# A change to a kernel

A Trainium2 kernel in raw Bass. Each change is traced through the code before it is run; then its result is given, and at the end why.

## The inputs

From the reference program:

~~~python
kernel_name = 'mk_prb_d1_jaxref_r8_0a79ff'
_drawn_inputs = setup_inputs
def setup_inputs(seed: int=0):
    np.random.seed(seed)
    _w = jnp.asarray
    def _L0_attn_setup():
        import jax, jax.numpy as jnp
        import numpy as np
        D_MODEL = 128
        N_HEADS = 16
        D_HEAD = 64
        LAMBDA_INIT = 0.8
        key = jax.random.key(seed)
        ks = jax.random.split(key, 6)
        B, S = (2, 256)
        std = 0.02
        x = jax.random.normal(ks[0], (B, S, D_MODEL), dtype=jnp.float32)
        Wq = jax.random.normal(ks[1], (D_MODEL, 2 * N_HEADS * D_HEAD), dtype=jnp.float32) * std
        Wk = jax.random.normal(ks[2], (D_MODEL, 2 * N_HEADS * D_HEAD), dtype=jnp.float32) * std
        Wv = jax.random.normal(ks[3], (D_MODEL, 2 * N_HEADS * D_HEAD), dtype=jnp.float32) * std
        Wo = jax.random.normal(ks[4], (N_HEADS * D_HEAD, D_MODEL), dtype=jnp.float32) * std
        lq1 = jnp.zeros((D_HEAD,), dtype=jnp.float32)
        lk1 = jnp.zeros((D_HEAD,), dtype=jnp.float32)
        lq2 = jnp.zeros((D_HEAD,), dtype=jnp.float32)
        lk2 = jnp.zeros((D_HEAD,), dtype=jnp.float32)
        return {'x': x, 'Wq': Wq, 'Wk': Wk, 'Wv': Wv, 'Wo': Wo, 'lq1': lq1, 'lk1': lk1, 'lq2': lq2, 'lk2': lk2}
    _L0_attn_in = _L0_attn_setup()
    def _L0_ffn_setup():
        import jax, jax.numpy as jnp
        import numpy as np
        T, Z, D_DIM = (8, 256, 128)
        N_EXP, P_SLOT, H = (64, 32, 128)
        LN_EPS = 1e-05
        key = jax.random.key(seed)
        k = jax.random.split(key, 5)
        s = 0.02
        return {'x': jax.random.normal(k[0], (T, Z, D_DIM), dtype=jnp.float32), 'phi_w': jax.random.normal(k[1], (N_EXP * P_SLOT, D_DIM), dtype=jnp.float32) * s, 'phi_b': jax.random.normal(k[2], (N_EXP * P_SLOT,), dtype=jnp.float32) * s, 'expert_w': jax.random.normal(k[3], (N_EXP, D_DIM, H), dtype=jnp.float32) * s, 'expert_b': jax.random.normal(k[4], (N_EXP, H), dtype=jnp.float32) * s}
    _L0_ffn_in = _L0_ffn_setup()
    _d = {'L0_attn_x': _L0_attn_in['x'], 'L0_attn_Wq': _L0_attn_in['Wq'], 'L0_attn_Wk': _L0_attn_in['Wk'], 'L0_attn_Wv': _L0_attn_in['Wv'], 'L0_attn_Wo': _L0_attn_in['Wo'], 'L0_attn_lq1': _L0_attn_in['lq1'], 'L0_attn_lk1': _L0_attn_in['lk1'], 'L0_attn_lq2': _L0_attn_in['lq2'], 'L0_attn_lk2': _L0_attn_in['lk2'], 'L0_ffn_phi_w': _L0_ffn_in['phi_w'], 'L0_ffn_phi_b': _L0_ffn_in['phi_b'], 'L0_ffn_expert_w': _L0_ffn_in['expert_w'], 'L0_ffn_expert_b': _L0_ffn_in['expert_b']}
    _x0 = _d['L0_attn_x']
    _d['L0_attn_x'] = jax.random.normal(jax.random.fold_in(jax.random.key(seed), 1), (16, 256, 128), dtype=_x0.dtype)
    del _x0
    return _d
def setup_inputs(seed=0):
    import zlib
    import numpy as np
    out = dict(_drawn_inputs(seed))
    spreads = {'L0_attn_lq1': (0.0, 2.0),
     'L0_attn_lk1': (0.0, 2.0),
     'L0_attn_lq2': (0.0, 0.8),
     'L0_attn_lk2': (0.0, 0.8)}
    factors = {'L0_attn_Wq': 8.0,
     'L0_attn_Wk': 8.0,
     'L0_attn_Wv': 8.0,
     'L0_attn_Wo': 8.0,
     'L0_ffn_phi_b': 64.0,
     'L0_ffn_phi_w': 8.0,
     'L0_ffn_expert_w': 8.0,
     'L0_ffn_expert_b': 55.394}
    for name, (base, spread) in spreads.items():
        noise = np.random.default_rng([zlib.crc32(name.encode()), seed]).standard_normal(out[name].shape)
        drawn = base * np.exp(spread * noise) if base else spread * noise
        out[name] = jnp.asarray(drawn.astype(out[name].dtype))
    for name, factor in factors.items():
        out[name] = (out[name] * factor).astype(out[name].dtype)
    return out
~~~

## The kernel

This version passes the check below. Parts that the changes do not touch are left out, as marked.

~~~python
from contextlib import ExitStack
import numpy as np
import concourse.bass as bass
from concourse import mybir
from concourse.alu_op_type import AluOpType as ALU
F32 = mybir.dt.float32
F32R = mybir.dt.float32r
BF16 = mybir.dt.bfloat16
ACT = mybir.ActivationFunctionType
AX = mybir.AxisListType
P = 128
NB, S, D = 16, 256, 128
NT = NB * S
NTT = NT // P
DH = 64
NH = 16
NHH = 2 * NH
G = 4
NG = NHH // G
GV = G * DH
NPAIR = NB // 2
PT = 2 * S
NU = NG * NPAIR
NV = 2 * NU
NE, NP_, NS_ = 64, 32, 2048
NST = NS_ // P
BK = 512
EB = BK // NP_
LAMBDA_INIT = 0.8
OUT_SCALE = 1.0 - LAMBDA_INIT
# ... lines 31 to 33 left out
ITER = NTT
def wait(eng, sem, value):
    if isinstance(value, int) and value <= 0:
        return
    eng.wait_ge(sem, value)
def live(i, n):
    return not isinstance(i, int) or 0 <= i < n
def f32(ap):
    return ap.bitcast(F32)
def product3(pe, out, w_hi, w_lo, m_hi, m_lo, start=True, stop=True):
# ... lines 44 to 49 stand in the diff
        def sb(name, shape, dt=F32):
# ... lines 51 to 68 stand in the diff
        root = sb("root", [P, NTT])
        rstd = sb("rstd", [P, NTT])
        quot = sb("quot", [P, NTT])
        shift = sb("shift", [P, NTT])
# ... lines 73 to 142 stand in the diff
                nc.gpsimd.memset(t[:], 0.0).then_inc(s_const, 1)
# ... lines 144 to 148 left out
            nc.gpsimd.affine_select(out=mask[:], in_=mask[:], compare_op=ALU.is_ge, fill=MASKED, base=0,
                                    pattern=[[0, G], [-1, P]], channel_multiplier=1).then_inc(s_const, 1)
            nc.gpsimd.memset(env["o_acc"][:], 0.0)
# ... lines 152 to 203 stand in the diff
            nc.vector.tensor_tensor(lprod[:], lqk[:, 0:4:2, :], lqk[:, 1:4:2, :], ALU.mult).then_inc(lam_step, 1)
            dve.wait_ge(lam_step, 1)
            nc.vector.tensor_reduce(ldot[:], lprod[:], AX.X, ALU.add).then_inc(lam_step, 1)
# ... lines 207 to 213 left out
            nc.vector.tensor_scalar(quot[:], quot[:], 0.5, None, ALU.mult).then_inc(ln_step, 1)
            dve.wait_ge(ln_step, 5)
            nc.vector.reciprocal(rstd[:], quot[:]).then_inc(ln_step, 1)
# ... lines 217 to 250 stand in the diff
            for n, (kind, i) in enumerate(jobs):
                if n >= NBANK:
                    pe.wait_ge(hi_out, n - NBANK + 1)
# ... lines 254 to 261 stand in the diff
                mm.then_inc(job_done, 1)
            pe.wait_ge(loaded["phib"], 16)
            pe.transpose(ps_b[:, 0:NST], phib_rows[:], ident[0:NST, 0:NST]).then_inc(phib_done, 1)
def main_phase(nc, env):
    with ExitStack() as ctx:
        def sb(name, shape, dt=F32):
            return ctx.enter_context(nc.sbuf_tensor(name, shape, dt))
        def psum(name, banks):
# ... lines 270 to 279 stand in the diff
        e0 = [sb(f"e0{q}", [P, G, P]) for q in range(2)]
        e1 = [sb(f"e1{q}", [P, G, S]) for q in range(2)]
        pT = sb("pT", [P, 3, BK])
# ... lines 283 to 291 stand in the diff
        dsum = sb("dsum", [P, 4, EB])
# ... lines 293 to 303 stand in the diff
        odd_half = sem("odd_half")
        qk_dve, qk_act, v_out, lg_out, xt_out, t_out, o_hi, o_lo, wo_out = (
            sem(n) for n in ("qk_dve", "qk_act", "v_out", "lg_out", "xt_out", "t_out", "o_hi", "o_lo", "wo_out"))
        max_done, exp_done, inv_done, norm_done = (sem(n) for n in ("max_done", "exp_done", "inv_done", "norm_done"))
# ... lines 308 to 323 left out
            return it + (j - n) // 4, (j - n) % 4
# ... lines 325 to 342 stand in the diff
                if not live(unit, NU):
                    return
# ... lines 345 to 354 stand in the diff
                    wait(sp, lg_mm, 4 * (it + 1))
                if live(it + 1, NTT):
                    for h in range(2):
                        sp.dma_start(f32(fx[h][:]), f32(xT[h][:, bass.ds((it + 1) * P, P)])).then_inc(fx_in, 16)
# ... lines 359 to 388 stand in the diff
            def take_bank(b, by, count):
                if b in last_use:
                    wait(pe, *last_use[b])
                last_use[b] = (by, count)
                return ps_tu[:, b, :]
            def transposes(v, q, k):
# ... lines 395 to 399 left out
                for i in range(4):
                    if k == 2:
                        src = e1[q][:, slot_of(i), P:S]
# ... lines 403 to 449 left out
            def output(v, j, unit):
                b, q = j % 2, (j // 2) % 2
                if b == 0:
                    pe.wait_ge(v_out, 2 * (unit + 1))
                    wait(pe, o_lo, unit)
                pe.wait_ge(t_out, 3 * (v + 1))
                for part in range(3):
                    for i in range(G) if part == 2 else (2 * part, 2 * part + 1):
                        rows, cols = slice((i % 2) * DH, (i % 2 + 1) * DH), slice(i * DH, (i + 1) * DH)
                        if part < 2:
                            mm = pe.matmul(ps_o[rows, 0, b * S:(b + 1) * S], v_sb[q][:, 2 * b, cols],
                                           pT[:, part, (i % 2) * S:(i % 2 + 1) * S],
                                           start=(b == 0 and part == 0), stop=False, skip_group_check=True)
                        else:
                            mm = pe.matmul(ps_o[rows, 0, b * S + P:(b + 1) * S], v_sb[q][:, 2 * b + 1, cols],
                                           pT[:, 2, i * P:(i + 1) * P], start=False, stop=(i >= G - 2),
                                           skip_group_check=True)
# ... lines 467 to 496 stand in the diff
                    if live(v - 2, NV):
                        transposes(v - 2, j % 2, k)
# ... lines 499 to 505 stand in the diff
                    qk_part(1)
                    turn(2)
                    qk_part(2)
                    qk_part(3)
# ... lines 510 to 528 stand in the diff
                project(0, 0, 0, i, i % 2)
            run(pe, step)
        @block.scalar
        def _(act):
# ... lines 533 to 537 left out
            def softmax_exp(v, j):
# ... lines 539 to 541 left out
                for n, k in enumerate(SB):
                    act.wait_ge(max_done, 3 * v + n + 1)
                    heads, width = (G, P) if k == 0 else (2, S)
                    for i in range(heads):
                        h = i if k == 0 else 2 * (k - 1) + i
                        c = h if k == 0 else G + h
                        dst = e0[q][:, h, :] if k == 0 else e1[q][:, h, :]
                        ins = nc.scalar.activation(dst, ps_s[:, k, i * width:(i + 1) * width], ACT.Exp,
                                                   bias=neg_max[:, q, c:c + 1], accum_out=total[:, q, c:c + 1])
                    ins.then_inc(exp_done, 1)
            def take_v(unit, j, half):
                if live(unit, NU):
                    act.wait_ge(v_mm, 2 * unit + half + 1)
                    wait(act, av_mm, 2 * (unit - 1))
                    nc.scalar.activation(v_sb[(j // 2) % 2][:, 2 * half:2 * half + 2, :],
                                         ps_tu[:, BANKS[j][f"v{half}"], :].rearrange("p (t n) -> p t n", t=2),
                                         ACT.Copy).then_inc(v_out, 1)
# ... lines 559 to 565 stand in the diff
                    if live(unit - 2, NU):
                        act.wait_ge(av_mm, 2 * (unit - 1))
                        wait(act, wo_mm, unit - 2)
                        nc.scalar.activation(o_t[0][:], ps_o[:, 0, :], ACT.Copy).then_inc(o_hi, 1)
                    transposed_out(v - 2, j % 2, 0)
                    take_v(unit, j, 0)
                    transposed_out(v - 2, j % 2, 1)
                    take_v(unit, j, 1)
                    transposed_out(v - 2, j % 2, 2)
                else:
                    for k in range(3):
                        transposed_out(v - 2, j % 2, k)
                    if live(unit + 1, NU):
                        for i in (2, 3):
                            take_keys(unit + 1, (j // 2 + 1) % 2, i, BANKS[j][f"p{i}"])
                t, jj = back(it, j, 6)
                if live(t, NTT):
                    act.wait_ge(c_sub, 4 * t + jj + 1)
                    bank = bank_of(logit, t, jj)
                    nc.scalar.activation(bank, bank, ACT.Exp).then_inc(c_exp, 1)
                t, jj = back(it, j, 1)
                if live(t, NTT):
                    act.wait_ge(d_sub, 4 * t + jj + 1)
                    bank = bank_of(disp, t, jj)
# ... lines 590 to 595 stand in the diff
        @block.vector
        def _(dve):
            def carry_wait(c, j):
                nc.vector.memset(spare[:, 4 * c + j:4 * c + j + 1], 0.0)
# ... lines 600 to 672 left out
            def slot_sum(t):
                if live(t, NTT):
                    dve.wait_ge(c_bank, 3 * (t + 1))
                    wait(dve, c_sum, t)
                    carry_wait(3, 3)
# ... lines 678 to 687 stand in the diff
                    next_queries(it, j, 1)
                    dispatch_inverse(*back(it, j, 2))
                    slot_max(*back(it, j, 1))
                else:
# ... lines 692 to 698 left out
                    if live(unit - 2, NU):
                        dve.wait_ge(wo_mm, unit - 1)
                        wait(dve, wo_out, unit - 2)
                        o = o_acc[:, bass.ds(((unit - 2) % NPAIR) * PT, PT)]
# ... lines 703 to 708 stand in the diff
                    slot_sum(it - 2)
                if live(it, NTT):
# ... lines 711 to 715 left out
                take_queries(0, 0, i, i % 2)
# ... lines 717 to 731 stand in the diff
                                            gmax[:, jj, :].unsqueeze(2).to_broadcast([P, EB, NP_]),
                                            ALU.subtract).then_inc(d_sub, 1)
                if live(v - 1, NV):
                    q = (j + 1) % 2
                    pool.wait_ge(inv_done, v)
                    nc.gpsimd.tensor_tensor(e0[q][:], e0[q][:], inv[:, q, 0:G].unsqueeze(2)
                                            .to_broadcast([P, G, P]), ALU.mult)
                    nc.gpsimd.tensor_tensor(e1[q][:], e1[q][:], inv[:, q, G:2 * G].unsqueeze(2)
# ... lines 740 to 759 stand in the diff
                                            .to_broadcast([P, EB, NP_]), ALU.subtract).then_inc(c_sub, 1)
            run(pool, step)
def experts_phase(nc, env):
    with ExitStack() as ctx:
        def sb(name, shape, dt=F32):
            return ctx.enter_context(nc.sbuf_tensor(name, shape, dt))
        def sem(name):
            return ctx.enter_context(nc.semaphore(name))
# ... lines 768 to 771 left out
        stats = sb("stats2", [P, NST, 6])
        mv = sb("mv2", [P, NST, 2])
        var, root, quot, rstd, shift = (sb(n, [P, NST]) for n in ("var2", "root2", "quot2", "rstd2", "shift2"))
        ln_c = sb("ln_c", [P, NTT * NP_])
        lse = sb("lse", [P, NTT, P // NP_, NP_])
        ps = ctx.enter_context(nc.psum_tensor("ps_e", [P, 8, BK], F32))
# ... lines 778 to 909 left out
def combine_phase(nc, env):
    with ExitStack() as ctx:
        def sb(name, shape, dt=F32):
            return ctx.enter_context(nc.sbuf_tensor(name, shape, dt))
        def psum(name, banks):
            return ctx.enter_context(nc.psum_tensor(name, [P, banks, BK], F32))
        def sem(name):
            return ctx.enter_context(nc.semaphore(name))
# ... lines 918 to 931 left out
        ident, xT, phiT, lseT = env["ident"], env["xT"], env["phiT"], env["lseT"]
# ... lines 933 to 993 left out
        def _(dve):
# ... lines 995 to 1005 left out
            for n in range(NST * NPAIR):
# ... lines 1007 to 1013 left out
                if st == 11 and p > 0:
# ... lines 1015 to 1020 stand in the diff
            return ctx.enter_context(nc.sbuf_tensor(name, shape, dt))
# ... lines 1022 to 1030 stand in the diff
        env["xn"] = sb("xn", [P, NTT, D])
        env["xT"] = [sb(f"xT{h}", [P, NT], F32R) for h in range(2)]
        env["phiT"] = [sb(f"phiT{h}", [P, NS_], F32R) for h in range(2)]
        env["phibT"] = sb("phibT", [P, NST])
        env["o_acc"] = sb("o_acc", [P, NT])
# ... lines 1036 to 1043 stand in the diff
        combine_phase(nc, env)
# ... lines 1045 to 1059 left out
~~~

## The check

Each version is built for the chip and then run in the instruction-level simulator with its race detector on. The run must end, and the outputs must be finite and agree with the reference within bounds. A version can fail by a data race, a semaphore race, a deadlock, NaN or inf, wrong values, a read of memory that it has not written, or a refusal by the build. The simulator fills memory that was never written with NaN and refuses most reads of bytes that still belong to an earlier tile.

## Change 1, to the kernel above

~~~diff
--- before.py
+++ after.py
@@ -44,6 +44,46 @@
     pe.matmul(out, w_hi, m_hi, start=start, stop=False, skip_group_check=True)
     pe.matmul(out, w_hi, m_lo, start=False, stop=False, skip_group_check=True)
     return pe.matmul(out, w_lo, m_hi, start=False, stop=stop, skip_group_check=True)
+def group_view(w, g):
+    return w.rearrange("p (s k r e d) -> k e p s r d", s=2, r=2, e=2, d=DH)[g // 2, g % 2]
+def load_projections(eng, env, g):
+    raw = env["a_raw"][:].rearrange("p (n s r d) -> p n s r d", n=2, s=2, r=2)
+    for n, name in enumerate(("wq", "wk")):
+        eng.dma_start(raw[:, n], group_view(env[name], g)).then_inc(env["a_raw_in"], 16)
+def load_values(eng, env, g):
+    eng.dma_start(env["v_raw"][:].rearrange("p (s r d) -> p s r d", s=2, r=2),
+                  group_view(env["wv"], g)).then_inc(env["v_raw_in"], 16)
+def load_output(eng, env, g):
+    rows = env["wo"].rearrange("(k h r d) m -> k r h d m", h=2, r=2, d=DH)[g // 2, g % 2]
+    for h in range(2):
+        eng.dma_start(env["wo_raw"][h * DH:(h + 1) * DH, :], rows[h]).then_inc(env["wo_raw_in"], 16)
+def value_halves(env):
+    for n, scale in enumerate((OUT_SCALE, env["neg_lam"][:])):
+        cols = slice(n * P, (n + 1) * P)
+        yield scale, env["v_raw"][:, cols], [w[:, cols] for w in env["v_w"]]
+def projections_high(nc, act, env, g):
+    act.wait_ge(env["a_raw_in"], 32 * (g + 1))
+    nc.scalar.activation(env["a_w"][0][:], env["a_raw"][:], ACT.Copy).then_inc(env["a_hi"], 1)
+def projections_low(nc, dve, env, g):
+    dve.wait_ge(env["a_hi"], g + 1)
+    nc.vector.tensor_tensor(env["a_w"][1][:], env["a_raw"][:], f32(env["a_w"][0][:]), ALU.subtract
+                            ).then_inc(env["a_lo"], 1)
+def values_high(nc, act, env, g):
+    act.wait_ge(env["v_raw_in"], 16 * (g + 1))
+    for scale, src, dst in value_halves(env):
+        nc.scalar.activation(dst[0], src, ACT.Identity, scale=scale).then_inc(env["v_hi"], 1)
+def values_low(nc, dve, env, g):
+    for n, (scale, src, dst) in enumerate(value_halves(env)):
+        dve.wait_ge(env["v_hi"], 2 * g + n + 1)
+        nc.vector.scalar_tensor_tensor(out=dst[1], in0=src, scalar=scale, in1=f32(dst[0]), op0=ALU.mult,
+                                       op1=ALU.subtract).then_inc(env["v_lo"], 1)
+def output_high(nc, act, env, g):
+    act.wait_ge(env["wo_raw_in"], 32 * (g + 1))
+    nc.scalar.activation(env["wo_w"][0][:], env["wo_raw"][:], ACT.Copy).then_inc(env["wo_hi"], 1)
+def output_low(nc, dve, env, g):
+    dve.wait_ge(env["wo_hi"], g + 1)
+    nc.vector.tensor_tensor(env["wo_w"][1][:], env["wo_raw"][:], f32(env["wo_w"][0][:]), ALU.subtract
+                            ).then_inc(env["wo_lo"], 1)
 def setup_phase(nc, env):
     NBANK = 6
     with ExitStack() as ctx:
@@ -51,18 +91,12 @@
             return ctx.enter_context(nc.sbuf_tensor(name, shape, dt))
         def sem(name):
             return ctx.enter_context(nc.semaphore(name))
-        wq, wk, wv = (sb(n, [P, NHH * DH]) for n in ("wq", "wk", "wv"))
-        wo = sb("wo", [P, NG, D])
-        v_parts = [sb(f"v_part{h}", [P, NG * GV], F32R) for h in range(2)]
-        wo_parts = [sb(f"wo_part{h}", [P, NG, D], F32R) for h in range(2)]
         phi_w = sb("phi_w", [P, NST, D])
-        stage = sb("stage", [P, 4, 2, BK], F32R)
         lqk = sb("lqk", [P, 4, DH])
         lprod = sb("lprod", [P, 2, DH])
         ldot = sb("ldot", [P, 2])
         lexp = sb("lexp", [P, 2])
         lam = sb("lam", [P, 1])
-        neg_lam = sb("neg_lam", [P, 1])
         stats = sb("stats", [P, NTT, 6])
         mv = sb("mv", [P, NTT, 2])
         var = sb("var", [P, NTT])
@@ -73,70 +107,48 @@
         phib_rows = sb("phib_rows", [NST, P])
         ps = ctx.enter_context(nc.psum_tensor("ps_setup", [P, NBANK, BK], F32))
         ps_b = ctx.enter_context(nc.psum_tensor("ps_phib", [P, BK], F32))
-        loaded = {n: sem("loaded_" + n) for n in ("x", "phi", "wq", "wk", "wv", "wo", "l", "phib")}
+        x_loaded = [sem(f"x_loaded{c}") for c in range(4)]
+        loaded = {n: sem("loaded_" + n) for n in ("phi", "l", "phib")}
         s_const = sem("s_const")
         job_done = sem("job_done")
         hi_out = sem("hi_out")
         lo_out = sem("lo_out")
         ln_step = sem("ln_step")
         var_root = sem("var_root")
-        xn_ready = sem("xn_ready")
+        xn_dve, xn_act = sem("xn_dve"), sem("xn_act")
         lam_step = sem("lam_step")
         lam_exp = sem("lam_exp")
-        w_hi, w_lo = sem("w_hi"), sem("w_lo")
-        g_hi, g_lo = sem("g_hi"), sem("g_lo")
-        a_stored = [sem(f"a_stored{i}") for i in range(4)]
-        w_stored = sem("w_stored")
         phib_done = sem("phib_done")
         phib_out = sem("phib_out")
         ident, identb, mask = env["ident"], env["identb"], env["mask"]
-        xT, phiT = env["xT"], env["phiT"]
-        a_dram, v_dram, wo_dram, x_sb = env["a_dram"], env["v_dram"], env["wo_dram"], env["xn"]
+        xT, phiT, x_sb, neg_lam = env["xT"], env["phiT"], env["xn"], env["neg_lam"]
+        x_tiles = env["x"].rearrange("(t p) d -> p t d", p=P)
+        QT = NTT // 4
+        N_DVE = 5
         jobs = [("phi", i) for i in range(4)] + [("x", i) for i in range(8)]
-        AHEAD = 4
         def parts(kind, i):
             return [t[:, i * BK:(i + 1) * BK] for t in (phiT if kind == "phi" else xT)]
-        def group_weights(g):
-            k, e = g // 2, g % 2
-            for n, w in enumerate((wq, wk)):
-                src = w[:].rearrange("p (s k r e d) -> p k e s r d", s=2, r=2, e=2, d=DH)[:, k, e]
-                dst = [stage[:, g % 4, h, n * GV:(n + 1) * GV].rearrange("p (s r d) -> p s r d", s=2, r=2)
-                       for h in range(2)]
-                yield src, dst
-        def wv_quarters():
-            for half in range(2):
-                for r in range(2):
-                    src = wv[:].rearrange("p (s k h r d) -> p s r k h d", s=2, h=2, r=2, d=DH)[:, half, r]
-                    dst = [v[:].rearrange("p (k r s h d) -> p s r k h d", r=2, s=2, h=2, d=DH)[:, half, r]
-                           for v in v_parts]
-                    yield (OUT_SCALE if half == 0 else neg_lam[:]), src, dst
         block = ctx.enter_context(nc.Block())
         @block.sync
         def _(sp):
-            sp.dma_start(x_sb[:], env["x"].rearrange("(t p) d -> p t d", p=P)).then_inc(loaded["x"], 16)
+            for c in (0, 2):
+                sp.dma_start(x_sb[:, c * QT:(c + 1) * QT, :], x_tiles[:, c * QT:(c + 1) * QT, :]
+                             ).then_inc(x_loaded[c], 16)
+            sp.dma_start(phi_w[:], env["phi_w"].rearrange("(t p) d -> p t d", p=P)).then_inc(loaded["phi"], 16)
             for i, v in enumerate(("lq1", "lk1", "lq2", "lk2")):
                 sp.dma_start(lqk[:, i, :], env[v].partition_broadcast(P)).then_inc(loaded["l"], 16)
-            sp.dma_start(phi_w[:], env["phi_w"].rearrange("(t p) d -> p t d", p=P)).then_inc(loaded["phi"], 16)
-            sp.dma_start(wv[:], env["wv"]).then_inc(loaded["wv"], 16)
-            for h in range(2):
-                for r in range(2):
-                    sp.dma_start(wo[h * DH:(h + 1) * DH, r::2, :],
-                                 env["wo"].rearrange("(k h r d) m -> h r d k m", h=2, r=2, d=DH)[h, r]
-                                 ).then_inc(loaded["wo"], 16)
-            for i in range(NG):
-                sp.wait_ge(g_hi, 2 * (i + 1))
-                sp.wait_ge(g_lo, 2 * (i + 1))
-                sp.dma_start(a_dram[i].rearrange("h p n -> p h n"), f32(stage[:, i % 4])).then_inc(a_stored[i % 4], 16)
-                if i == 3:
-                    sp.wait_ge(w_hi, 5)
-                    sp.wait_ge(w_lo, 5)
+            load_output(sp, env, 0)
+            sp.dma_start(phib_rows[:], env["phi_b"].rearrange("(t p) -> t p", p=P)).then_inc(loaded["phib"], 16)
+            sp.dma_start(env["bias"][:], env["phi_b"].partition_broadcast(P)).then_inc(env["bias_in"], 16)
+            for q in range(2):
+                sp.wait_ge(hi_out, 4 + q + 1)
+                sp.wait_ge(lo_out, 4 + q + 1)
+                for h in range(2):
+                    sp.dma_start(f32(env["xs"][q][h][:]), f32(xT[h][:, q * PT:(q + 1) * PT])
+                                 ).then_inc(env["xs_in"][q], 16)
+                if q == 0:
                     for h in range(2):
-                        sp.dma_start(v_dram[:, h].rearrange("g p n -> p g n"),
-                                     f32(v_parts[h][:]).rearrange("p (g n) -> p g n", g=NG)).then_inc(w_stored, 16)
-                        sp.dma_start(wo_dram[:, h].rearrange("g p n -> p g n"), f32(wo_parts[h][:])).then_inc(w_stored, 16)
-            for q in range(4):
-                sp.wait_ge(a_stored[q], 16 * NG // 4)
-            sp.wait_ge(w_stored, 64)
+                        sp.dma_start(f32(env["fx"][h][:]), f32(xT[h][:, 0:P])).then_inc(env["fx_in"], 16)
         @block.gpsimd
         def _(pool):
             for t in (ident, identb):
@@ -152,52 +164,45 @@
             nc.gpsimd.memset(env["xt_acc"][:], 0.0)
         @block.scalar
         def _(act):
-            act.dma_start(wq[:], env["wq"]).then_inc(loaded["wq"], 16)
-            act.dma_start(wk[:], env["wk"]).then_inc(loaded["wk"], 16)
-            act.dma_start(phib_rows[:], env["phi_b"].rearrange("(t p) -> t p", p=P)).then_inc(loaded["phib"], 16)
+            for c in (1, 3):
+                act.dma_start(x_sb[:, c * QT:(c + 1) * QT, :], x_tiles[:, c * QT:(c + 1) * QT, :]
+                              ).then_inc(x_loaded[c], 16)
+            load_projections(act, env, 0)
+            load_values(act, env, 0)
             def take_hi(n):
                 act.wait_ge(job_done, n + 1)
                 nc.scalar.activation(parts(*jobs[n])[0], ps[:, n % NBANK, :], ACT.Copy).then_inc(hi_out, 1)
-            def take_group(g):
-                wait(act, a_stored[g % 4], 16 * (g // 4))
-                for src, dst in group_weights(g):
-                    nc.scalar.activation(dst[0], src, ACT.Copy).then_inc(g_hi, 1)
-            act.wait_ge(loaded["wq"], 16)
-            act.wait_ge(loaded["wk"], 16)
-            for g in range(4):
-                take_group(g)
-            for n in range(AHEAD):
-                take_hi(n)
             act.wait_ge(ln_step, 1)
             nc.scalar.activation(root[:], var[:], ACT.Sqrt).then_inc(var_root, 1)
             act.wait_ge(lam_step, 2)
             nc.scalar.activation(lexp[:], ldot[:], ACT.Exp).then_inc(lam_exp, 1)
+            for n in range(4):
+                take_hi(n)
+            projections_high(nc, act, env, 0)
             act.wait_ge(ln_step, 7)
-            for t in range(NTT // 2, NTT):
-                last = nc.scalar.activation(x_sb[:, t, :], x_sb[:, t, :], ACT.Identity, bias=shift[:, t:t + 1],
-                                            scale=rstd[:, t:t + 1])
-            last.then_inc(xn_ready, 1)
-            for n in range(AHEAD, len(jobs)):
+            for t in range(4 * N_DVE, NTT):
+                ins = nc.scalar.activation(x_sb[:, t, :], x_sb[:, t, :], ACT.Identity, bias=shift[:, t:t + 1],
+                                           scale=rstd[:, t:t + 1])
+                if t % 4 == 3:
+                    ins.then_inc(xn_act, 1)
+            for n in range(4, len(jobs)):
                 take_hi(n)
-                if jobs[n] == ("x", 3):
-                    act.wait_ge(loaded["wo"], 64)
-                    nc.scalar.activation(wo_parts[0][:], wo[:], ACT.Copy).then_inc(w_hi, 1)
-                    act.wait_ge(loaded["wv"], 16)
-                    act.wait_ge(lam_step, 4)
-                    for scale, src, dst in wv_quarters():
-                        nc.scalar.activation(dst[0], src, ACT.Identity, scale=scale).then_inc(w_hi, 1)
-            for g in range(4, NG):
-                take_group(g)
+            act.wait_ge(lam_step, 4)
+            values_high(nc, act, env, 0)
+            output_high(nc, act, env, 0)
             act.wait_ge(phib_done, 1)
             nc.scalar.activation(env["phibT"][:], ps_b[:, 0:NST], ACT.Copy).then_inc(phib_out, 1)
         @block.vector
         def _(dve):
-            dve.wait_ge(loaded["x"], 16)
-            for t in range(NTT):
-                nc.vector.bn_stats(stats[:, t, :], x_sb[:, t, :])
-            dve.drain()
-            for t in range(NTT):
-                nc.vector.bn_aggr(mv[:, t, :], stats[:, t, :])
+            for half in range(2):
+                tiles = range(half * NTT // 2, (half + 1) * NTT // 2)
+                for t in tiles:
+                    if t % QT == 0:
+                        dve.wait_ge(x_loaded[t // QT], 16)
+                    nc.vector.bn_stats(stats[:, t, :], x_sb[:, t, :])
+                dve.drain()
+                for t in tiles:
+                    nc.vector.bn_aggr(mv[:, t, :], stats[:, t, :])
             dve.drain()
             nc.vector.tensor_scalar(var[:], mv[:, :, 1], EPS, None, ALU.add).then_inc(ln_step, 1)
             dve.wait_ge(loaded["l"], 64)
@@ -217,34 +222,26 @@
             dve.wait_ge(ln_step, 6)
             nc.vector.scalar_tensor_tensor(out=shift[:], in0=mv[:, :, 0], scalar=-1.0, in1=rstd[:], op0=ALU.mult,
                                            op1=ALU.mult).then_inc(ln_step, 1)
-            for t in range(NTT // 2):
-                last = nc.vector.tensor_scalar(x_sb[:, t, :], x_sb[:, t, :], mv[:, t, 0:1], rstd[:, t:t + 1],
-                                               ALU.subtract, ALU.mult)
-            last.then_inc(xn_ready, 1)
+            for t in range(4 * N_DVE):
+                ins = nc.vector.tensor_scalar(x_sb[:, t, :], x_sb[:, t, :], mv[:, t, 0:1], rstd[:, t:t + 1],
+                                              ALU.subtract, ALU.mult)
+                if t % 4 == 3:
+                    ins.then_inc(xn_dve, 1)
+            def take_lo(n):
+                hi, lo = parts(*jobs[n])
+                dve.wait_ge(hi_out, n + 1)
+                nc.vector.tensor_tensor(lo, ps[:, n % NBANK, :], f32(hi), ALU.subtract).then_inc(lo_out, 1)
+            for n in range(4):
+                take_lo(n)
+            projections_low(nc, dve, env, 0)
             dve.wait_ge(lam_exp, 1)
             nc.vector.tensor_tensor(lam[:], lexp[:, 0:1], lexp[:, 1:2], ALU.subtract).then_inc(lam_step, 1)
             dve.wait_ge(lam_step, 3)
             nc.vector.tensor_scalar(neg_lam[:], lam[:], LAMBDA_INIT, -OUT_SCALE, ALU.add, ALU.mult).then_inc(lam_step, 1)
-            dve.wait_ge(lam_step, 4)
-            def take_group_lo(g):
-                for n, (src, dst) in enumerate(group_weights(g)):
-                    dve.wait_ge(g_hi, 2 * g + n + 1)
-                    nc.vector.tensor_tensor(dst[1], src, f32(dst[0]), ALU.subtract).then_inc(g_lo, 1)
-            for g in range(4):
-                take_group_lo(g)
-            for n, (kind, i) in enumerate(jobs):
-                hi, lo = parts(kind, i)
-                dve.wait_ge(hi_out, n + 1)
-                nc.vector.tensor_tensor(lo, ps[:, n % NBANK, :], f32(hi), ALU.subtract).then_inc(lo_out, 1)
-                if (kind, i) == ("x", 3):
-                    dve.wait_ge(w_hi, 1)
-                    nc.vector.tensor_tensor(wo_parts[1][:], wo[:], f32(wo_parts[0][:]), ALU.subtract).then_inc(w_lo, 1)
-                    for n_hi, (scale, src, dst) in enumerate(wv_quarters()):
-                        dve.wait_ge(w_hi, n_hi + 2)
-                        nc.vector.scalar_tensor_tensor(out=dst[1], in0=src, scalar=scale, in1=f32(dst[0]),
-                                                       op0=ALU.mult, op1=ALU.subtract).then_inc(w_lo, 1)
-            for g in range(4, NG):
-                take_group_lo(g)
+            for n in range(4, len(jobs)):
+                take_lo(n)
+            values_low(nc, dve, env, 0)
+            output_low(nc, dve, env, 0)
         @block.tensor
         def _(pe):
             pe.wait_ge(s_const, 6)
@@ -254,8 +251,11 @@
                     pe.wait_ge(lo_out, n - NBANK + 1)
                 if kind == "phi" and i == 0:
                     pe.wait_ge(loaded["phi"], 16)
-                if kind == "x" and i == 0:
-                    pe.wait_ge(xn_ready, 2)
+                if kind == "x":
+                    if i < N_DVE:
+                        pe.wait_ge(xn_dve, i + 1)
+                    else:
+                        pe.wait_ge(xn_act, i - N_DVE + 1)
                 for j in range(4):
                     src = phi_w if kind == "phi" else x_sb
                     mm = pe.transpose(ps[:, n % NBANK, j * P:(j + 1) * P], src[:, 4 * i + j, :], ident[:])
@@ -270,10 +270,6 @@
             return ctx.enter_context(nc.psum_tensor(name, [P, banks, BK], F32))
         def sem(name):
             return ctx.enter_context(nc.semaphore(name))
-        xs = [[sb(f"xs{q}{h}", [P, PT], F32R) for h in range(2)] for q in range(2)]
-        a_w = [sb(f"a_w{h}", [P, G * P], F32R) for h in range(2)]
-        v_w = [sb(f"v_w{h}", [P, GV], F32R) for h in range(2)]
-        wo_w = [sb(f"wo_w{h}", [P, D], F32R) for h in range(2)]
         o_t = [sb(f"o_t{h}", [P, PT], F32R) for h in range(2)]
         qk = [sb(f"qk{q}", [P, 4, PT]) for q in range(2)]
         v_sb = [sb(f"v_sb{q}", [P, 4, GV]) for q in range(2)]
@@ -283,9 +279,7 @@
         neg_max = sb("neg_max", [P, 2, 2 * G])
         total = sb("total", [P, 2, 2 * G])
         inv = sb("inv", [P, 2, 2 * G])
-        fx = [sb(f"fx{h}", [P, P], F32R) for h in range(2)]
         fxn = sb("fxn", [P, D])
-        bias = sb("bias", [P, NS_])
         logit = sb("logit", [P, 2 * NS_])
         disp = sb("disp", [P, 2 * NS_])
         gmax = sb("gmax", [P, 4, EB])
@@ -293,11 +287,9 @@
         dinv = sb("dinv", [P, 4, EB])
         m_run = sb("m_run", [P, BK])
         spare = sb("spare", [P, 20])
-        pool_spare = sb("pool_spare", [P, 18])
         ps_tu, ps_s, ps_t, ps_o = psum("ps_tu", 2), psum("ps_s", 3), psum("ps_t", 2), psum("ps_o", 1)
-        xs_in = [sem("xs_in0"), sem("xs_in1")]
-        a_in, v_in, wo_in, fx_in, fxn_in, bias_in = (
-            sem(n) for n in ("a_in", "v_in", "wo_in", "fx_in", "fxn_in", "bias_in"))
+        xs_in, fx_in, bias_in = env["xs_in"], env["fx_in"], env["bias_in"]
+        fxn_in = sem("fxn_in")
         qk_mm, v_mm, lg_mm, xt_mm, t_mm, av_mm, wo_mm = (
             sem(n) for n in ("qk_mm", "v_mm", "lg_mm", "xt_mm", "t_mm", "av_mm", "wo_mm"))
         s_mm = [sem(f"s_mm{k}") for k in range(3)]
@@ -325,18 +317,21 @@
         ident, identb, mask = env["ident"], env["identb"], env["mask"]
         xT, phiT, o_acc, xt_acc = env["xT"], env["phiT"], env["o_acc"], env["xt_acc"]
         m_all, c_all = env["m_all"], env["c_all"]
-        a_dram, v_dram, wo_dram, x_sb = env["a_dram"], env["v_dram"], env["wo_dram"], env["xn"]
+        x_sb, xs, a_w, v_w, wo_w = env["xn"], env["xs"], env["a_w"], env["v_w"], env["wo_w"]
+        fx, bias = env["fx"], env["bias"]
+        PER = NPAIR // 2
         block = ctx.enter_context(nc.Block())
         def run(eng, step):
-            for it in range(3):
+            for it in range(PER):
                 for j in range(4):
-                    step(it, j)
-            with eng.Fori(3, ITER - 1) as it:
+                    step(it, j, 0, it)
+            with eng.Fori(1, NG - 1) as g:
+                for kk in range(PER):
+                    for j in range(4):
+                        step(PER * g + kk, j, g, kk)
+            for it in range(ITER - PER, ITER + 2):
                 for j in range(4):
-                    step(it, j)
-            for it in range(ITER - 1, ITER + 2):
-                for j in range(4):
-                    step(it, j)
+                    step(it, j, it // PER, it % PER)
         @block.sync
         def _(sp):
             def load_xs(unit, q, pair):
@@ -345,10 +340,6 @@
                 wait(sp, v_mm, 2 * (unit - 1))
                 for h in range(2):
                     sp.dma_start(f32(xs[q][h][:]), f32(xT[h][:, bass.ds(pair * PT, PT)])).then_inc(xs_in[q], 16)
-            def load_group(g, w, dram, count, per_unit, s_in):
-                wait(sp, count, per_unit * NPAIR * g)
-                for h in range(2):
-                    sp.dma_start(f32(w[h][:]), dram[g, h]).then_inc(s_in, 16)
             def load_tile(it):
                 if live(it, NTT):
                     wait(sp, xt_mm, 4 * it)
@@ -359,30 +350,26 @@
                 if live(it, NTT):
                     sp.dma_start(fxn[:], x_sb[:].rearrange("p t d -> p (t d)")[:, bass.ds(it * D, D)]
                                  ).then_inc(fxn_in, 16)
-            def iteration(it, kk, g, last=False):
+            def iteration(it, kk, g):
                 load_xs(2 * it + 2, 0, (2 * kk + 2) % NPAIR)
-                if kk == 0 and not (isinstance(g, int) and g == 0):
-                    load_group(g, wo_w, wo_dram, wo_mm, 1, wo_in)
-                if kk == per - 1 and not last:
-                    load_group(g + 1, a_w, a_dram, qk_mm, G, a_in)
-                    load_group(g + 1, v_w, v_dram, v_mm, 2, v_in)
+                if live(g + 1, NG):
+                    if kk == 0:
+                        sp.wait_ge(env["a_lo"], g + 1)
+                        load_projections(sp, env, g + 1)
+                        sp.wait_ge(env["v_lo"], 2 * (g + 1))
+                        load_values(sp, env, g + 1)
+                    if kk == 1:
+                        sp.wait_ge(env["wo_lo"], g + 1)
+                        load_output(sp, env, g + 1)
                 load_xs(2 * it + 3, 1, (2 * kk + 3) % NPAIR)
                 load_tile(it)
-            per = NPAIR // 2
-            load_group(0, a_w, a_dram, qk_mm, G, a_in)
-            load_xs(0, 0, 0)
-            load_group(0, v_w, v_dram, v_mm, 2, v_in)
-            load_group(0, wo_w, wo_dram, wo_mm, 1, wo_in)
-            load_xs(1, 1, 1)
-            load_tile(-1)
-            sp.dma_start(bias[:], env["phi_b"].partition_broadcast(P)).then_inc(bias_in, 16)
-            for it in range(per):
+            for it in range(PER):
                 iteration(it, it, 0)
             with sp.Fori(1, NG - 1) as g:
-                for kk in range(per):
-                    iteration(g * per + kk, kk, g)
-            for kk in range(per):
-                iteration(ITER - per + kk, kk, NG - 1, last=True)
+                for kk in range(PER):
+                    iteration(g * PER + kk, kk, g)
+            for it in range(ITER - PER, ITER):
+                iteration(it, it % PER, NG - 1)
         @block.tensor
         def _(pe):
             last_use = {}
@@ -467,30 +454,33 @@
                 mm.then_inc(av_mm, 1)
             def project(unit, q, g, i, b):
                 if i == 0:
-                    pe.wait_ge(a_in, 32 * (g + 1))
+                    pe.wait_ge(env["a_hi"], g + 1)
+                    pe.wait_ge(env["a_lo"], g + 1)
                     pe.wait_ge(xs_in[q], 32 * (unit // 2 + 1))
                 out = take_bank(b, qk_dve if i < 2 else qk_act, 2 * unit + i % 2 + 1)
                 product3(pe, out, a_w[0][:, i * P:(i + 1) * P], a_w[1][:, i * P:(i + 1) * P],
                          xs[q][0][:], xs[q][1][:]).then_inc(qk_mm, 1)
             def make_v(unit, q, g, half, b):
                 if half == 0:
-                    pe.wait_ge(v_in, 32 * (g + 1))
+                    pe.wait_ge(env["v_hi"], 2 * (g + 1))
+                    pe.wait_ge(env["v_lo"], 2 * (g + 1))
                 out = take_bank(b, v_out, 2 * unit + half + 1)
                 for i in range(2):
                     w = slice((2 * half + i) * P, (2 * half + i + 1) * P)
                     mm = product3(pe, out[:, i * GV:(i + 1) * GV], xs[q][0][:, w], xs[q][1][:, w], v_w[0][:], v_w[1][:])
                 mm.then_inc(v_mm, 1)
-            def times_wo(unit, b):
-                pe.wait_ge(wo_in, 32 * (unit // NPAIR + 1))
+            def times_wo(unit, g, b):
+                pe.wait_ge(env["wo_hi"], g + 1)
+                pe.wait_ge(env["wo_lo"], g + 1)
                 pe.wait_ge(o_hi, unit + 1)
                 pe.wait_ge(o_lo, unit + 1)
                 out = take_bank(b, wo_out, unit + 1)
                 product3(pe, out, wo_w[0][:], wo_w[1][:], o_t[0][:], o_t[1][:]).then_inc(wo_mm, 1)
-            def step(it, j):
+            def step(it, j, g, kk):
                 v = 4 * it + j
                 unit = 2 * it + j // 2
                 use = BANKS[j]
-                if j == 0 and (not isinstance(it, int) or it == ITER - 1):
+                if j == 0 and kk == 0 and not (isinstance(g, int) and g == 0):
                     last_use[BANKS[3]["lg"]] = (lg_out, 4 * it)
                     last_use[BANKS[3]["xt"]] = (xt_out, 4 * (it - 1))
                 def turn(k):
@@ -499,7 +489,7 @@
                 if j % 2 == 1:
                     def qk_part(i):
                         if live(unit + 1, NU):
-                            project(unit + 1, (j // 2 + 1) % 2, (2 * it + j // 2 + 1) // NPAIR, i, use[f"p{i}"])
+                            project(unit + 1, (j // 2 + 1) % 2, g + 1 if (kk, j) == (PER - 1, 3) else g, i, use[f"p{i}"])
                     turn(0)
                     qk_part(0)
                     turn(1)
@@ -510,19 +500,19 @@
                 else:
                     turn(0)
                     if live(unit, NU):
-                        make_v(unit, (j // 2) % 2, (2 * it + j // 2) // NPAIR, 0, use["v0"])
+                        make_v(unit, (j // 2) % 2, g, 0, use["v0"])
                     turn(1)
                     if live(unit, NU):
-                        make_v(unit, (j // 2) % 2, (2 * it + j // 2) // NPAIR, 1, use["v1"])
+                        make_v(unit, (j // 2) % 2, g, 1, use["v1"])
                     turn(2)
                     if live(unit - 2, NU):
-                        times_wo(unit - 2, use["wo"])
+                        times_wo(unit - 2, g - 1 if kk == 0 else g, use["wo"])
                 if live(v, NV):
                     scores(v, j, unit)
+                if live(v - 2, NV):
+                    output(v - 2, (j + 2) % 4, unit - 1)
                 if live(it, NTT):
                     logits(it, j)
-                if live(v - 2, NV):
-                    output(v - 2, (j + 2) % 4, unit - 1)
                 if live(it - 1, NTT):
                     dispatch(it - 1, j)
             for i in range(G):
@@ -559,7 +549,7 @@
             def take_keys(unit, q, i, b):
                 act.wait_ge(qk_mm, G * unit + i + 1)
                 nc.scalar.activation(qk[q][:, i, :], ps_tu[:, b, :], ACT.Copy).then_inc(qk_act, 1)
-            def step(it, j):
+            def step(it, j, g, kk):
                 v = 4 * it + j
                 unit = 2 * it + j // 2
                 if j % 2 == 0:
@@ -590,6 +580,15 @@
                     nc.scalar.activation(bank, bank, ACT.Exp).then_inc(d_exp, 1)
                 if live(v, NV):
                     softmax_exp(v, j)
+                if live(g + 1, NG) and (kk, j) == (PER - 1, 1):
+                    act.wait_ge(qk_mm, G * NPAIR * (g + 1))
+                    projections_high(nc, act, env, g + 1)
+                if live(g + 1, NG) and (kk, j) == (PER - 1, 2):
+                    act.wait_ge(v_mm, 2 * NPAIR * (g + 1))
+                    values_high(nc, act, env, g + 1)
+                if live(g, NG) and (kk, j) == (0, 2) and not (isinstance(g, int) and g == 0):
+                    act.wait_ge(wo_mm, NPAIR * g)
+                    output_high(nc, act, env, g)
             for i in (2, 3):
                 take_keys(0, 0, i, i % 2)
             run(act, step)
@@ -678,10 +677,14 @@
                     nc.vector.tensor_reduce(c_all[:, bass.ds(t * NP_, NP_)],
                                             by_expert(bank_of(logit, t, 3)).rearrange("p e s -> p s e"), AX.X,
                                             ALU.add).then_inc(c_sum, 1)
-            def step(it, j):
+            def step(it, j, g, kk):
                 v = 4 * it + j
                 unit = 2 * it + j // 2
                 inverse(v - 1, (j + 1) % 2)
+                if live(g + 1, NG) and (kk, j) == (PER - 1, 3):
+                    values_low(nc, dve, env, g + 1)
+                if live(g, NG) and (kk, j) == (0, 3) and not (isinstance(g, int) and g == 0):
+                    output_low(nc, dve, env, g)
                 if j % 2 == 1:
                     next_queries(it, j, 0)
                     dispatch_sum(*back(it, j, 2))
@@ -703,6 +706,8 @@
                         nc.vector.tensor_tensor(o, ps_tu[:, BANKS[j]["wo"], :], o, ALU.add).then_inc(wo_out, 1)
                 if live(v, NV):
                     bank_max(v, j)
+                if live(g + 1, NG) and (kk, j) == (PER - 1, 2):
+                    projections_low(nc, dve, env, g + 1)
                 if j == 0:
                     slot_max_end(it - 1)
                 if j == 3:
@@ -717,15 +722,13 @@
             run(dve, step)
         @block.gpsimd
         def _(pool):
-            def carry_wait(c, j):
-                nc.gpsimd.tensor_tensor(pool_spare[:, 4 * c + j:4 * c + j + 1], pool_spare[:, 16:17],
-                                        pool_spare[:, 17:18], ALU.mult)
-            nc.gpsimd.memset(pool_spare[:], 0.0)
-            pool.drain()
-            def step(it, j):
+            def first_tile():
+                pool.wait_ge(fx_in, 32)
+            def step(it, j, g, kk):
                 v = 4 * it + j
                 t, jj = back(it, j, 1)
                 if live(t, NTT):
+                    first_tile()
                     pool.wait_ge(g_done, 4 * t + jj + 1)
                     wait(pool, xt_mm, 4 * (t - 2) + jj + 1)
                     nc.gpsimd.tensor_tensor(by_expert(bank_of(disp, t, jj)), by_expert(bank_of(logit, t, jj)),
@@ -740,20 +743,21 @@
                                             .to_broadcast([P, G, S]), ALU.mult).then_inc(norm_done, 1)
                 t, jj = back(it, j, 7)
                 if live(t, NTT) and jj > 0:
+                    first_tile()
                     pool.wait_ge(c_exp, 4 * t + jj + 1)
                     wait(pool, c_bank, 3 * t + jj - 1)
-                    carry_wait(1, j)
                     bank = bank_of(logit, t, jj)
                     nc.gpsimd.tensor_tensor(bank, bank, bank_of(logit, t, jj - 1), ALU.add).then_inc(c_bank, 1)
                 t, jj = back(it, j, 2)
                 if live(t, NTT):
+                    first_tile()
                     pool.wait_ge(d_inv, 4 * t + jj + 1)
-                    carry_wait(2, j)
                     bank = by_expert(bank_of(disp, t, jj))
                     nc.gpsimd.tensor_tensor(bank, bank, dinv[:, jj, :].unsqueeze(2).to_broadcast([P, EB, NP_]),
                                             ALU.mult).then_inc(d_norm, 1)
                 t, jj = back(it, j, 5)
                 if live(t, NTT):
+                    first_tile()
                     pool.wait_ge(m_done, t + 1)
                     bank = by_expert(bank_of(logit, t, jj))
                     nc.gpsimd.tensor_tensor(bank, bank, m_all[:, bass.ds(t * NP_, NP_)].unsqueeze(1)
@@ -1015,6 +1019,19 @@
                     add_x(p - 1)
             finish(NPAIR - 1)
             add_x(NPAIR - 1)
+def shared_buffers(nc, ctx, env):
+    def sb(name, shape, dt=F32):
+        return ctx.enter_context(nc.sbuf_tensor(name, shape, dt))
+    env["xs"] = [[sb(f"xs{q}{h}", [P, PT], F32R) for h in range(2)] for q in range(2)]
+    env["a_raw"] = sb("a_raw", [P, G * P])
+    env["v_raw"] = sb("v_raw", [P, GV])
+    env["wo_raw"] = sb("wo_raw", [P, D])
+    env["a_w"] = [sb(f"a_w{h}", [P, G * P], F32R) for h in range(2)]
+    env["v_w"] = [sb(f"v_w{h}", [P, GV], F32R) for h in range(2)]
+    env["wo_w"] = [sb(f"wo_w{h}", [P, D], F32R) for h in range(2)]
+    env["fx"] = [sb(f"fx{h}", [P, P], F32R) for h in range(2)]
+    env["bias"] = sb("bias", [P, NS_])
+    env["neg_lam"] = sb("neg_lam", [P, 1])
 def build(nc, x, wq, wk, wv, wo, lq1, lk1, lq2, lk2, phi_w, phi_b, expert_w, expert_b, out):
     with ExitStack() as ctx:
         def sb(name, shape, dt=F32):
@@ -1022,9 +1039,12 @@
         env = dict(x=x.rearrange("b s d -> (b s) d"), wq=wq, wk=wk, wv=wv, wo=wo, lq1=lq1, lk1=lk1, lq2=lq2, lk2=lk2,
                    phi_w=phi_w, phi_b=phi_b, expert_w=expert_w, expert_b=expert_b,
                    out=out.rearrange("b s d -> (b s) d"))
-        env["a_dram"] = nc.dram_tensor("a_scratch", [NG, 2, P, G * P], F32, kind="Internal").ap()
-        env["v_dram"] = nc.dram_tensor("v_scratch", [NG, 2, P, GV], F32, kind="Internal").ap()
-        env["wo_dram"] = nc.dram_tensor("wo_scratch", [NG, 2, P, D], F32, kind="Internal").ap()
+        def sem(name):
+            return ctx.enter_context(nc.semaphore(name))
+        for name in ("a_raw_in", "v_raw_in", "wo_raw_in", "a_hi", "a_lo", "v_hi", "v_lo", "wo_hi", "wo_lo", "fx_in",
+                     "bias_in"):
+            env[name] = sem(name)
+        env["xs_in"] = [sem("xs_in0"), sem("xs_in1")]
         env["ident"] = sb("ident", [P, P])
         env["identb"] = sb("identb", [P, P], BF16)
         env["mask"] = sb("mask", [P, G, P], BF16)
@@ -1036,8 +1056,10 @@
         env["xt_acc"] = sb("xt_acc", [P, NS_])
         env["m_all"] = sb("m_all", [P, NTT * NP_])
         env["c_all"] = sb("c_all", [P, NTT * NP_])
-        setup_phase(nc, env)
-        main_phase(nc, env)
+        with ExitStack() as inner:
+            shared_buffers(nc, inner, env)
+            setup_phase(nc, env)
+            main_phase(nc, env)
         env["y_t"] = [sb(f"y_t{h}", [P, NST, D], F32R) for h in range(2)]
         env["lseT"] = sb("lseT", [P, NT])
         experts_phase(nc, env)
~~~

### Trace

1. The hunks, in order.
- Helpers: `group_view`, `load_*`, `*_high`, `*_low`. They touch `a_raw`, `v_raw`, `wo_raw`, `a_w`, `v_w`, `wo_w` and nine new semaphores.
- Setup: weight tiles and DRAM scratch stores removed; `x` loaded in four quarters on two queues; `xs`, `fx`, `bias` and group 0 prefetched; `xn_ready` split into `xn_dve` and `xn_act`.
- Main: buffers move to `shared_buffers`; `run` loops over groups; SP loads raw weights; PE waits on hi/lo counts; `output` moves before `logits`; ACT and DVE split the next group's weights; Pool drops `carry_wait` and waits on `fx_in`.
- Build: an inner stack, new semaphores.

2. Do the new views select the same weights? The old values used `"p (s k h r d)"` with group 2k+r and columns (s h d). The new `"p (s k r e d) -> k e p s r d"` at `[g // 2, g % 2]` gives group 2k+e and columns (s r d), the same after renaming. The q/k view is the old one. For `wo`, old slot 2k+r with rows h*64+d equals `[g//2, g%2]` followed by `rows[h]`. Scales: columns 0:128 are s=0 with `OUT_SCALE`, 128:256 are s=1 with `neg_lam`. The values are the same.

3. Setup, x path. Quarters of 8 tiles have one semaphore each, and `dve.wait_ge(x_loaded[t // QT], 16)` falls at t=0, 8, 16, 24. Each half has a drain between `bn_stats` and `bn_aggr`. DVE normalises tiles 0..19 and increments at 3, 7, 11, 15, 19 (5 times); ACT does 20..31 and increments at 23, 27, 31 (3). PE waits `i + 1` for i=0..4 and `i - N_DVE + 1` = 1..3 for i=5..7. ACT's in-place writes follow `ln_step` 7, which follows the DVE reads through drains.

4. Setup order. ACT: Sqrt, Exp, hi 0..3, `a_hi`, its tiles, hi 4..11, `v_hi`, `wo_hi`. DVE: normalise, lo 0..3, `a_lo`, lambda, lo 4..11, `v_lo`, `wo_lo`. Job 6 on PE needs `hi_out` and `lo_out` of 1, already produced. No cycle appears.

5. `dve.wait_ge(lam_step, 4)` is gone. Can DVE read its own `neg_lam` stale? The Trainium skill's VectorE page says the DRAIN does not make such a read safe. The second half of `values_low` waits `v_hi` >= 2, and ACT incremented it only after `act.wait_ge(lam_step, 4)`. The completion chain orders it.

6. SP's early copies: `xs[0]` and `fx` need xT columns 0:512, job n=4; the waits are 5 on both counts. `xs[1]` needs job 5; the waits are 6. These DMAs may outlive the setup block, but `xs`, `fx` and `bias` live in `inner`, above both phases. PE's `xs_in` wait for units 0 and 1 is 32, two DMAs of 16. `load_tile(it)` then brings tile it+1, so `load_tile(-1)` is replaced exactly. The bias consumer's wait is in unprinted lines; its semaphore keeps its name and count 16.

7. Raw buffers. Group 1 loads at SP kk=0 after `a_lo` >= 1 and `v_lo` >= 2, so `a_raw` and `v_raw` have been read by both engines: each lo waited for its hi. At kk=1, `wo_lo` >= g+1. Two batches never share a semaphore in flight, since `a_lo` g+1 implies `a_raw_in` 32(g+1) was met. That matters because the DMA page warns that an intermediate count proves nothing about which bytes have landed.

8. `a_w` overwrite. At g=0, it=3, j=1: unit=6, PE projects unit 7 and `qk_mm` reaches 32. ACT has already taken keys at 32 in that step and then waits `G * NPAIR * (g + 1)` = 32. `a_hi` becomes 2; DVE at j=2 waits 2 and makes `a_lo` 2; PE at j=3 projects unit 8 with argument g+1=1, waiting 2 and 2. Middle g=4: `qk_mm` 160, then 6. Last g=6: 224, group 7, wait 8. At g=7 `live(8, NG)` is false.

9. `v_w`: at it=3, j=2 PE makes V for unit 7, `v_mm`=16; ACT waits 16 after `take_v` in the same step, giving `v_hi` 3 and 4. DVE at j=3 waits 3 and 4. PE's unit 8 at it=4, j=0 waits 4 and 4. ACT overwriting the hi part is also behind DVE's read of it, because PE waited `v_lo` first.

10. `wo_w`: in group g, kk=0, PE uses `g - 1` for units 8g-2 (j=0) and 8g-1 (j=2), so `wo_mm` becomes 8g. ACT after j=2 waits `NPAIR * g`, and DVE at j=3 writes lo. PE at kk=1, j=0 takes unit 8g with g. Tail it=32: g=8, units 62 and 63 use 7, and `live(8, NG)` stops a reload. SP at kk=1 waits `wo_lo` g+1, due at DVE (0,3). Does that DVE step need SP's blocked loads? It needs unit 8g+2 and at most tile 4g+1, both issued at kk=0. Closed.

11. Loops: it=0..3 static, g=1..6 covers 4..27, then 28..33 static. `last_use` could go stale across the back edge. `ps_tu` has two banks, and at j=0, kk=0, g nonzero both are reset to `(lg_out, 4*it)` and `(xt_out, 4*(it-1))`. After it-1, logits gives 4(it-1)+4 and dispatch of it-2 gives 4(it-2)+4. Both match, at 4, 8, 28 and 32.

12. `output` before `logits`: can PE block on something that needs the later logits? At even j it needs `t_out` 3(v-1), from ACT copies early in step v, `v_out` 2*unit, from ACT copies two steps earlier, and `o_lo`, which `times_wo` already required earlier in the step. The printed ACT parts put `transposed_out` before softmax and the logit work, and `output` uses `ps_o`, no `ps_tu` bank. No cycle is visible; some DVE lines are left out.

13. Pool. Removing `carry_wait` leaves two waits before the c_bank add, the same shape as the d_sub block with `g_done` and `xt_mm`; the d_norm block has one wait, like c_sub. The pool-to-pool read of the previous bank is still covered by `c_bank` >= 3t+jj-1. Could `fx_in` 32 be met by the wrong increments? The third increment needs `lg_mm` >= 4, which follows the first two. Closed by `wait(sp, lg_mm, 4 * (it + 1))`.

14. Space per partition in bytes. Outer buffers: 1792 + 16384 + 32768 + 16384 + 64 + 16384 + 8192 + 8192 = 100160. Shared: 8192 + 2048 + 1024 + 512 + 4096 + 2048 + 1024 + 1024 + 8192 + 4 = 28164. Main: 4096 + 16384 + 8192 + 4096 + 8192 + 6144 + 192 + 512 + 32768 + 768 + 2048 + 80 = 83472. Sum 211796. The SBUF page gives 224 - 16 = 208 KiB, 212992. About 1196 bytes remain, enough for small padding. Setup dropped about 68 KiB of its own. `y_t` comes after `inner` closes.

15. Operand legality: the new operands are SBUF only, fp32 or its F32R form, as before. The raw DMAs are plain fp32 with a contiguous last dim, and the partition is dim 0 on the SBUF side. Whether the builder accepts four dims with a register index is not something the Trainium skill says; nothing printed speaks against it.

16. Weighing. No fault was met. The riskiest new access is ACT overwriting `a_w[0]` while PE may still read it, closed by `act.wait_ge(qk_mm, G * NPAIR * (g + 1))`. Residual risk is the thin space margin and the unprinted DVE lines. The forecast is a pass.

Verdict before the run: it passes the check (chance of passing: 83 in 100).

### Result

The version passed the check.

## Why change 1 passed

A near version was refused by the build:

~~~text
AssertionError: Cannot rearrange SBTensorHandle or PSumTensorHandle across different partitions
  line 1063, in build: setup_phase(nc, env)
  line 165, in setup_phase: @block.scalar
  line 170, in _: load_projections(act, env, 0)
  line 50, in load_projections: raw = env["a_raw"][:].rearrange("p (n s r d) -> n p s r d", n=2, s=2, r=2)
~~~

From that version to this one (the hunks that bear on the fault; 4 others are left out):

~~~diff
--- before.py
+++ after.py
@@ -48,7 +48,7 @@
     return w.rearrange("p (s k r e d) -> k e p s r d", s=2, r=2, e=2, d=DH)[g // 2, g % 2]
 def load_projections(eng, env, g):
-    raw = env["a_raw"][:].rearrange("p (n s r d) -> n p s r d", n=2, s=2, r=2)
+    raw = env["a_raw"][:].rearrange("p (n s r d) -> p n s r d", n=2, s=2, r=2)
     for n, name in enumerate(("wq", "wk")):
-        eng.dma_start(raw[n], group_view(env[name], g)).then_inc(env["a_raw_in"], 16)
+        eng.dma_start(raw[:, n], group_view(env[name], g)).then_inc(env["a_raw_in"], 16)
 def load_values(eng, env, g):
     eng.dma_start(env["v_raw"][:].rearrange("p (s r d) -> p s r d", s=2, r=2),
~~~

The easiest place to break was the SBUF side of the new raw-weight loads. `load_projections` views `a_raw` as `"p (n s r d) -> p n s r d"` and takes `raw[:, n]`, so the partition stays dim 0 and `n` only picks a half of each partition's row. The near version wrote `-> n p s r d` with `raw[n]`. The builder stopped there, in the first call `load_projections(act, env, 0)`, with "Cannot rearrange SBTensorHandle or PSumTensorHandle across different partitions". The deciding rule comes from that message. The skill's SBUF page agrees in substance, since an operand takes its partitions from dim 0 alone. The DRAM-side `group_view` may move the partition axis.

Four other hunks also differ between the two versions and are not printed. What the near version would do in a run is not known, because the build stopped first.

Behind this, reuse of the single-copy weights is ordered by `act.wait_ge(qk_mm, G * NPAIR * (g + 1))`, `act.wait_ge(v_mm, 2 * NPAIR * (g + 1))` and `act.wait_ge(wo_mm, NPAIR * g)`. SP reloads the raw tiles only behind `a_lo`, `v_lo` and `wo_lo`.

On a chip. No chip run of this version is shown, and a pass in the simulator leaves that open.

The trace in hindsight. Step 15 decided the build question with "the partition is dim 0 on the SBUF side", briefly and without quoting the `a_raw` view; steps 7 to 10 closed the reuse of buffers. Step 13 is false twice. "leaves two waits before the c_bank add": there are three, `first_tile()`, `c_exp` and `c_bank` (the last skipped when its value is 0). "the d_norm block has one wait": it has two, `first_tile()` and `d_inv`. Step 14 recounts to 211796 bytes of about 208 KiB, leaving about 1,200, and the build's acceptance settles that margin, as it does step 15's doubt about the register-indexed view. Step 11 rested on the left-out `BANKS` and step 12 on left-out DVE lines; the simulator pass met no failure there.

To carry over. When a change adds a rearranged view of an SBUF tile as a DMA destination, check that the partition axis stays first and that group or half indices fall on later dims; move the partition axis only on the DRAM side.
